# A change to a kernel

A Trainium2 kernel in raw Bass. Each change is traced through the code before it is run; then its result is given, and at the end why.

## The inputs

From the reference program:

~~~python
kernel_name = 'mk_lm_tower_d1_tok_ids2048_r4_aa84c8'
~~~

The reference program's inputs, by name, type and shape:

~~~text
x: int32 [8, 1024]
L0_tok_frequencies: float32 [50257, 64]
L0_tok_phases: float32 [50257, 64]
L0_tok_amplitudes: float32 [50257, 64]
L0_tok_W_proj: float32 [512, 128]
L0_tok_b_proj: float32 [512]
L0_tok_token_bias: float32 [50257, 512]
L0_attn_q_w: float32 [512, 512]
L0_attn_q_b: float32 [512]
L0_attn_k_w: float32 [512, 512]
L0_attn_k_b: float32 [512]
L0_attn_v_w: float32 [512, 512]
L0_attn_v_b: float32 [512]
L0_attn_o_w: float32 [512, 512]
L0_attn_o_b: float32 [512]
L0_ffn_gate_w: float32 [32, 512]
L0_ffn_bias: float32 [32]
L0_ffn_w_gate: float32 [32, 256, 512]
L0_ffn_w_up: float32 [32, 256, 512]
L0_ffn_w_down: float32 [32, 512, 256]
L0_ffn_sg: float32 [256, 512]
L0_ffn_su: float32 [256, 512]
L0_ffn_sd: float32 [512, 256]
~~~

## The kernel

This version passes the check below. Parts that the changes do not touch are left out, as marked.

~~~python
from contextlib import ExitStack
import concourse.bass as bass
from concourse import mybir
F32 = mybir.dt.float32
BF16 = mybir.dt.bfloat16
I32 = mybir.dt.int32
U32 = mybir.dt.uint32
ALU = mybir.AluOpType
ACT = mybir.ActivationFunctionType
AXX = mybir.AxisListType.X
EXP_LN_TABLES = "natural_log_exp_and_others"
P = 128
NB, T = 8, 1024
D = 512
DC = D // P
NF = 64
H, HD = 16, 32
G = H * HD // P
HG = H // G
NT = T // P
E, TOPK, INNER, CAP = 32, 6, 256, 192
MC = INNER // P
HALF = T // 2
SCALE = HD ** -0.5
ROUTED_SCALE = 1.5
LIMIT = 10.0
EPS = 1e-5
NROW = NF * 3 + D
XROW = D + 1 + E
TOKENS = NB * T
SLOT_T = CAP // 2
NEG = -1e30
def wait_from_1(eng, sem, value):
    if isinstance(value, int) and value <= 0:
        return
    eng.wait_ge(sem, value)
def wait_apart(eng, sem, value, passed):
    wait_from_1(eng, sem, value)
    eng.sem_inc(passed, 1)
class Chain:
    def __init__(self, eng, sem, before):
        self.eng, self.sem, self.before, self.n = eng, sem, before, 0
    def done(self, instruction):
        instruction.then_inc(self.sem, 1)
        self.n += 1
    def wait(self):
        wait_from_1(self.eng, self.sem, self.before + self.n)
    def wait_apart(self, passed):
        wait_apart(self.eng, self.sem, self.before + self.n, passed)
TWO_PI = 6.283185307179586
ROUND = 12582912.0
# ... lines 52 to 54 left out
PI_BELOW = 3.1415925
def embed(nc, io, dram):
    with ExitStack() as ctx:
        def sb(name, shape, dt=F32):
            return ctx.enter_context(nc.sbuf_tensor("e_" + name, shape, dt))
        def sem(name):
            return ctx.enter_context(nc.semaphore("e_" + name))
# ... lines 62 to 89 left out
        ps_wave = [ctx.enter_context(nc.psum_tensor(f"e_ps_wave{p}", [P, 512], F32)) for p in range(2)]
        ps_hid = [ctx.enter_context(nc.psum_tensor(f"e_ps_hid{p}", [P, 512], F32)) for p in range(2)]
        ps_tr = [ctx.enter_context(nc.psum_tensor(f"e_ps_tr{p}", [P, 512], F32)) for p in range(2)]
# ... lines 93 to 116 left out
        DVE_STEPS = 8 + 2 * NT + 1
        N_CONSTS = 9
        TWO = 2
# ... lines 120 to 157 left out
            def gather(pair, p):
                b = pair * 2 + p
                pool.wait_ge(rows_free[p], pair + 1)
                nc.gpsimd.tensor_copy(index[:, p, :], index_all[:, bass.ds(b * NT, NT)]).then_inc(index_done, 1)
                wait_apart(pool, index_done, b + 1, passed)
                for t in range(NT):
                    nc.gpsimd.indirect_dma_start(
                        rows[p][:, t, :], None, io["table"],
                        bass.IndirectOffsetOnAxis(ap=index[:, p, t:t + 1], axis=0)).then_inc(rows_in[p], 16)
            def add_output_bias(pair, p):
                b = pair * 2 + p
                for t in range(NT):
                    pool.wait_ge(normed_done, NT * b + t + 1)
                    nc.gpsimd.tensor_tensor(hidden[p][:, t, :], hidden[p][:, t, :], b_out[:],
                                            ALU.add).then_inc(residual_done, 1)
# ... lines 173 to 239 left out
        def _(act):
            act.sem_inc(waves_t_done, 1)
            act.sem_inc(normed_t_done, TWO)
            with act.Fori(0, NB // 2) as pair:
                for p in range(2):
# ... lines 245 to 250 left out
                    for q in range(2):
                        act.wait_ge(wave_ps_full, 2 * b + q + 1 + TWO)
                        nc.scalar.activation(waves_t[:, 4 * q:4 * q + 4, :],
                                             ps_wave[q][:].rearrange("p (t m) -> p t m", t=4),
                                             ACT.Identity).then_inc(waves_t_done, 1)
                    act.wait_ge(variance_done, b + 1)
                    nc.scalar.activation(deviation[:], deviation[:], ACT.Sqrt, bias=eps[:]).then_inc(deviation_done, 1)
                    act.wait_ge(normed_out[p], 16 * pair + 16)
                    for t in range(NT):
                        act.wait_ge(tr_ps_full, NT * b + t + 5)
                        nc.scalar.activation(normed_t[p][:, :, t * P:(t + 1) * P],
                                             ps_tr[t % 2][:].rearrange("p (c m) -> p c m", c=DC),
                                             ACT.Identity).then_inc(normed_t_done, 1)
        @block.tensor
        def _(pe):
# ... lines 266 to 297 left out
ITEMS = [(half, j, h) for half in range(2) for j in range(NT * (half + 1) // 2) for h in range(HG)]
N_ITEMS = len(ITEMS)
HALF_ITEMS = HG * NT // 2
LAG = 2
N_GROUPS = N_ITEMS // HG
HALF_GROUPS = HALF_ITEMS // HG
FINAL = G * NB
SOFT_LEAST = 2.0 ** -62
N_PROBS = HG + LAG
PIECES = HALF // P
ROWS = [(i, h, c) for i in range(NT) for h in range(HG) for c in range(1 + (i >= NT // 2))]
FIRST_LATE_ROW = HG * NT // 2
ROWS_FROM, ROWS_TO = 8, 41
MAX_SLOT = 43
N_ROW_USES = len(ROWS) + 2
PROJECTIONS = [("q", 0), ("k", 0), ("q", 1), ("k", 1), ("v", 0), ("v", 1)]
N_PROJ = len(PROJECTIONS)
QUARTERS = 4
Q_SLOTS = 11
# ... lines 317 to 331 left out
        first = 2 if tail else 0
# ... lines 333 to 339 left out
PER_QUARTER = 2 + 2 + 1 + MC + 2 + 1
assert PER_QUARTER * QUARTERS % 2 == 0 and N_PROJ % 2 == 0
def attend(nc, io, dram):
    with ExitStack() as ctx:
        def sb(name, shape, dt=F32):
            return ctx.enter_context(nc.sbuf_tensor("a_" + name, shape, dt))
        def ps(name):
            return ctx.enter_context(nc.psum_tensor("a_" + name, [P, 512], F32))
        def sem(name):
            return ctx.enter_context(nc.semaphore("a_" + name))
# ... lines 350 to 360 left out
        decay = sb("decay", [P, T])
        S2 = 2 * HD + 5
        q_first, k_first = ([sb(f"{n}_first{p}", [P, HG, T], BF16) for p in range(2)] for n in "qk")
        q_second, k_second = ([sb(f"{n}_second{p}", [P, HG, T], BF16) for p in range(2)] for n in "qk")
        normed_t = sb("normed_t", [P, DC, T])
        values = [sb(f"values{p}", [P, NT, HG // 2, 3, HD]) for p in range(2)]
        probs = [sb(f"probs{k}", [P, HALF]) for k in range(N_PROBS)]
        attn_t = sb("attn_t", [P, G, T])
        exact = [sb(f"exact{p}", [P, HALF]) for p in range(2)]
        hi, mid, lo = ([sb(f"{n}{p}", [P, HALF], BF16) for p in range(2)] for n in ("hi", "mid", "lo"))
        row_max = sb("row_max", [P, NT, HG, 2])
        max_cols = sb("max_cols", [P, NT, HG], BF16)
        max_rows = sb("max_rows", [P, T], BF16)
        unused = max_rows.rearrange("p (k t) -> p k t", k=2)
        sum_inv = sb("sum_inv", [P, HALF])
        hidden = [sb(f"hidden{j}", [P, D]) for j in range(2)]
        rows = [sb(f"rows{p}", [P, 2, XROW]) for p in range(2)]
# ... lines 378 to 395 left out
        ps_rows = [ps(f"ps_rows{k}") for k in range(2)]
        ps_scores = [ps(f"ps_scores{k}") for k in range(2)]
        ps_heads = [ps(f"ps_heads{k}") for k in range(2)]
        ps_dense = [ps(f"ps_dense{k}") for k in range(2)]
        consts_in, consts_made = sem("consts_in"), sem("consts_made")
        normed_in = sem("normed_in")
        dense_full = [sem(f"dense_full{k}") for k in range(2)]
        dense_free = [sem(f"dense_free{k}") for k in range(2)]
        hi_done, rest_done, mid_done, lo_done = (sem(n) for n in ("hi_done", "rest_done", "mid_done", "lo_done"))
        q_parts_out, k_parts_out = sem("q_parts_out"), sem("k_parts_out")
        stacks_in = [sem(f"stacks_in{k}") for k in range(2)]
        rows_full, rows_done, max_done, max_rows_in = (
            sem(n) for n in ("rows_full", "rows_done", "max_done", "max_rows_in"))
        scores_full, exp_done, attn_added = (
            sem(n) for n in ("scores_full", "exp_done", "attn_added"))
        heads_taken, sums_inverted, heads_done = sem("heads_taken"), sem("sums_inverted"), sem("heads_done")
        hidden_in = [sem(f"hidden_in{j}") for j in range(2)]
        out_stored = [sem(f"out_stored{j}") for j in range(2)]
        tail_step = sem("tail_step")
        var_done, rstd_log, rstd_guessed, normed_done = (
            sem(n) for n in ("var_done", "rstd_log", "rstd_guessed", "normed_done"))
        gate_e_done, inner_done = sem("gate_e_done"), sem("inner_done")
        minus_abs_done, soft_e_done, soft_ln_done, soft_done, root_log, root_guessed = (
            sem(n) for n in ("minus_abs_done", "soft_e_done", "soft_ln_done", "soft_done", "root_log", "root_guessed"))
        counted, placed, scattered, rows_free = (sem(n) for n in ("counted", "placed", "scattered", "rows_free"))
        passed = sem("passed")
        consts = [(q_w, "q_w"), (k_w, "k_w"), (v_w, "v_w"), (o_w, "o_w"), (sg, "sg"), (su, "su"), (sd, "sd"),
                  (router_w, "router_w"), (q_b, "q_b"), (k_b, "k_b"), (router_b, "router_b"),
                  (ident, "c_ident"), (experts_row, "c_experts"), (token, "c_token"), (decay, "c_decay")]
        before_f = probs[0][:, 0:P]
        query_rows_f = attn_t[2 * HD:S2, 0, :]
        key_rows_f = attn_t[2 * HD:S2, 1, :]
        N_CONSTS = len(consts) + 3
        N_MADE = 3
        FREE = 16
        PART_READS = 16 * 6
        SCATTERS = 16 * 2 * TOPK
        TAIL_STEPS = 47
        def dense_before(s, tails, n):
            return N_PROJ // 2 * (s + 1) + PER_QUARTER * QUARTERS // 2 * tails + n // 2
        def shape(n):
            half, j, h = ITEMS[n]
            i0 = max(half * HALF, j * P)
            return half, j, h, i0, (half + 1) * HALF - i0
        def row_items(n):
            k = N_ROWS_PER(n), N_ROWS_PER(n + 1)
            return range(*k)
        def N_ROWS_PER(n):
            return min(max(n - ROWS_FROM, 0), ROWS_TO - ROWS_FROM) * len(ROWS) // (ROWS_TO - ROWS_FROM)
        def row_shape(k):
            i, h, c = ROWS[k]
            return i, h, c, c * HALF, min((i + 1) * P, (c + 1) * HALF) - c * HALF
        def number_of(uses, kind, arg):
            return next(n for slot in uses for k, a, n in slot if (k, a) == (kind, arg))
        block = ctx.enter_context(nc.Block())
        @block.sync
        def _(sp):
# ... lines 453 to 460 left out
            def load_normed(b):
                sp.dma_start(normed_t[:], dram["normed_t"][b]).then_inc(normed_in, 16)
            def write_parts(s, p, k):
                cols = slice(k // 2 * HALF, (k // 2 + 1) * HALF)
                parts, order, done = ((dram["q_parts"], (mid, hi, lo), q_parts_out) if k % 2 == 0 else
                                      (dram["k_parts"], (lo, hi, mid, hi), k_parts_out))
                wait_apart(sp, stacks_in[k // 2], PART_READS * (s - 1), passed)
                wait_from_1(sp, lo_done, 4 * s + k + 1)
                for n, src in enumerate(order):
                    sp.dma_start(parts[p, :, n, :, cols], src[k % 2][:]).then_inc(done, 16)
            def read_stacks(s, p, k):
                cols = slice(k // 2 * HALF, (k // 2 + 1) * HALF)
                if k % 2 == 0:
                    src = dram["q_parts"][p].rearrange("h n d t -> (n d) h t")
                    wait_apart(sp, q_parts_out, 16 * 3 * (2 * s + k // 2 + 1), passed)
                    moves = ((q_first, 0, 0), (q_first, 2 * HD, 0), (q_second, 0, HD))
                else:
                    src = dram["k_parts"][p].rearrange("h n d t -> (n d) h t")
# ... lines 479 to 481 left out
                for dst, to, at in moves:
                    sp.dma_start(dst[p][to:to + 2 * HD, :, cols], src[at:at + 2 * HD, :, cols]).then_inc(stacks_in[k // 2], 16)
            def stacks(s, p):
                write_parts(s, p, 0)
                write_parts(s, p, 1)
                for k in (2, 3):
                    read_stacks(s, p, k - 2)
                    write_parts(s, p, k)
                read_stacks(s, p, 2)
                read_stacks(s, p, 3)
            def move_maxima(s, p):
                wait_from_1(sp, rows_done, N_ROW_USES * (s + 1))
                for h in range(HG):
                    sp.dma_start(k_second[p][2 * HD:2 * HD + 1, h, :],
                                 max_rows[h:h + 1, :]).then_inc(max_rows_in, 16)
            def load_hidden(b, q, j):
                wait_from_1(sp, out_stored[j], FREE + 16 * (QUARTERS * b + q))
                rows_of = slice((2 * q + j) * P, (2 * q + j + 1) * P)
                sp.dma_start(hidden[j][:], dram["hidden"][b, rows_of, :]).then_inc(hidden_in[j], 16)
            def store_out(s, b, q, j, uses):
                n = number_of(uses, "down", (q, j))
                sp.wait_ge(dense_free[n % 2], dense_before(s, b, n) + 1)
                rows_of = slice((2 * q + j) * P, (2 * q + j + 1) * P)
                sp.dma_start(out_rows[b, rows_of, :], hidden[j][:]).then_inc(out_stored[j], 16)
            def tail(s, b, q, uses):
                for j in range(2):
                    store_out(s, b, q, j, uses)
                if q + 1 < QUARTERS:
                    for j in range(2):
                        load_hidden(b, q + 1, j)
            def step(s, g, p, b=None, last=False, tail_b=None):
                uses = plan(not last, tail_b is not None)
                if tail_b is not None:
                    for j in range(2):
                        load_hidden(tail_b, 0, j)
                if not last:
                    stacks(s + 1, 1 - p)
                if g == 2 and b is not None:
                    sp.wait_ge(dense_full[1], dense_before(s, b, 0) + N_PROJ // 2)
                    load_normed(b + 1)
                if tail_b is not None:
                    for q in range(QUARTERS - 1):
                        tail(s, tail_b, q, uses)
                if not last:
                    move_maxima(s + 1, 1 - p)
                if tail_b is not None:
                    tail(s, tail_b, QUARTERS - 1, uses)
# ... lines 529 to 546 left out
        def _(pool):
# ... lines 548 to 554 left out
            def split(s, k):
                pool.wait_ge(hi_done, 4 * s + k + 1)
                wait_from_1(pool, mid_done, 4 * s + k)
                wait_from_1(pool, lo_done, 4 * s + k)
                nc.gpsimd.tensor_tensor(exact[k % 2][:], exact[k % 2][:], hi[k % 2][:], ALU.subtract).then_inc(rest_done, 1)
                pool.wait_ge(mid_done, 4 * s + k + 1)
                nc.gpsimd.tensor_tensor(lo[k % 2][:], exact[k % 2][:], mid[k % 2][:], ALU.subtract).then_inc(lo_done, 1)
            def scatter(b, q):
                wait_apart(pool, placed, QUARTERS * b + q + 1, passed)
                for j in range(2):
                    for k in range(TOPK):
                        nc.gpsimd.indirect_dma_start(
                            slot_rows, bass.IndirectOffsetOnAxis(ap=place_i[q % 2][:, j, k:k + 1], axis=0), rows[q % 2][:, j, :],
                            None, bounds_check=E * CAP - 1, oob_is_err=False).then_inc(scattered, 16)
            def scatter_through(b, q):
                pool.wait_ge(scattered, SCATTERS * (QUARTERS * b + q + 1))
                pool.sem_inc(rows_free, 1)
            def step(s, last=False, tail_b=None):
                uses = plan(not last, tail_b is not None)
                for n in range(N_ITEMS):
                    for kind, arg, _ in uses[n]:
                        if kind in ("q", "k"):
                            split(s + 1, 2 * arg + (kind == "k"))
                    if tail_b is not None and n > 0 and n % Q_SLOTS == 0:
                        q = n // Q_SLOTS - 1
                        if q > 0:
                            scatter_through(tail_b, q - 1)
                        scatter(tail_b, q)
                if tail_b is not None:
                    scatter_through(tail_b, QUARTERS - 1)
            for k in range(4):
# ... lines 586 to 597 left out
        def _(act):
# ... lines 599 to 602 left out
            def take_projection(s, g, k, bank, before):
                wait_from_1(act, lo_done, 4 * s + k - 1)
                act.wait_ge(dense_full[bank], before + 1)
                bias, scale = (q_b, SCALE) if k % 2 == 0 else (k_b, 1.0)
                nc.scalar.activation(exact[k % 2][:], ps_dense[bank][:], ACT.Identity, bias=bias[:, g:g + 1],
                                     scale=scale).then_inc(dense_free[bank], 1)
            def soften(s, n):
                width = shape(n)[4]
                if n % HG == LAG:
                    wait_from_1(act, attn_added, N_GROUPS * s + n // HG)
                act.wait_ge(scores_full, N_ITEMS * s + n + 1)
                nc.scalar.activation(probs[n % N_PROBS][:, 0:width], ps_scores[n % 2][:, 0:width],
                                     ACT.Exp).then_inc(exp_done, 1)
            def take_heads(s, g, half, groups, waits=()):
                wait_from_1(act, heads_done, 2 * s + half)
                for semaphore, value in waits:
                    act.wait_ge(semaphore, value)
                act.wait_ge(attn_added, groups)
                for h in range(HG):
                    own, other = slice(h * HD, (h + 1) * HD), slice((h ^ 1) * HD, ((h ^ 1) + 1) * HD)
                    nc.scalar.activation(sum_inv[own, :], ps_heads[h % 2][other, :], ACT.Identity)
                    taken = nc.scalar.activation(attn_t[own, g, half * HALF:(half + 1) * HALF], ps_heads[h % 2][own, :],
                                                 ACT.Identity)
                taken.then_inc(heads_taken, 1)
            def guess_rstd(x):
                act.wait_ge(var_done, x + 1)
                nc.scalar.activation(rstd[:], variance[:], ACT.Ln).then_inc(rstd_log, 1)
                act.wait_ge(rstd_log, x + 1)
                nc.scalar.activation(rstd[:], rstd[:], ACT.Exp, scale=-0.5).then_inc(rstd_guessed, 1)
            def take_turned(j, bank, before):
                act.wait_ge(dense_full[bank], before + 1)
                nc.scalar.activation(rows_t[:, :, j * P:(j + 1) * P],
                                     ps_dense[bank][:].rearrange("p (c m) -> p c m", c=DC),
                                     ACT.Identity).then_inc(dense_free[bank], 1)
            def soften_gate(x, m, bank, before):
                wait_from_1(act, inner_done, MC * x + m)
                act.wait_ge(dense_full[bank], before + 1)
                nc.scalar.activation(gate_e[:], ps_dense[bank][:, 0:2 * P], ACT.Exp, scale=-1.0).then_inc(gate_e_done, 1)
            def soft_plus(x):
                act.wait_ge(minus_abs_done, x + 1)
                nc.scalar.activation(soft_e[:], minus_abs[:], ACT.Exp).then_inc(soft_e_done, 1)
                act.wait_ge(soft_e_done, x + 1)
                nc.scalar.activation(soft_ln[:], soft_e[:], ACT.Ln, bias=1.0).then_inc(soft_ln_done, 1)
            def guess_root(x):
                act.wait_ge(soft_done, x + 1)
                nc.scalar.activation(score[:], soft[:], ACT.Ln).then_inc(root_log, 1)
                act.wait_ge(root_log, x + 1)
                nc.scalar.activation(score[:], score[:], ACT.Exp, scale=0.5).then_inc(root_guessed, 1)
            def dense(s, g, tails, slot, tail_b):
                for kind, arg, n in slot:
# ... lines 653 to 659 left out
                    x = tail_b * QUARTERS + q
                    if kind == "out" and j == 1:
                        guess_rstd(x)
                    elif kind == "turn":
# ... lines 664 to 666 left out
                    elif kind == "up":
                        soften_gate(x, j, bank, before)
                        if j == 0:
                            guess_root(x)
            def step(s, g, tails, first=False, last=False, tail_b=None):
                uses = plan(not last, tail_b is not None)
                for n in range(N_ITEMS):
                    soften(s, n)
                    if n == LAG - 1 and not first:
                        waits = [(dense_full[k], dense_before(s, tails, 0)) for k in range(2)] if g == 1 else ()
                        take_heads(s - 1, (g - 1) % G, 1, N_GROUPS * s, waits)
                    if n == HALF_ITEMS + LAG - 1:
                        waits = ()
                        if tail_b is not None:
                            n_out = number_of(uses, "out", (1, 1))
                            waits = [(dense_full[n_out % 2], dense_before(s, tails, n_out) + 1)]
                        take_heads(s, g, 0, N_GROUPS * s + HALF_GROUPS, waits)
                    dense(s, (g + 1) % G, tails, uses[n], tail_b)
            for k, (kind, half) in enumerate(PROJECTIONS[:4]):
                take_projection(0, 0, 2 * half + (kind == "k"), k % 2, k // 2)
            step(0, 0, 0, first=True)
            with act.Fori(0, NB - 1) as b:
                for g in (1, 2, 3):
                    step(b * G + g, g, b)
                step(b * G + G, 0, b, tail_b=b)
            for g in (1, 2, 3):
                step((NB - 1) * G + g, g, NB - 1, last=(g == G - 1))
            take_heads(FINAL - 1, G - 1, 1, N_GROUPS * FINAL)
            for slot in plan(False, True):
                dense(FINAL - 1, 0, NB - 1, slot, NB - 1)
        @block.vector
        def _(dve):
# ... lines 699 to 702 left out
            for p in range(2):
                for h in range(HG):
                    nc.vector.tensor_copy(q_second[p][2 * HD:S2, h, :], query_rows_f)
                    last_copy = nc.vector.tensor_copy(k_second[p][2 * HD:S2, h, :], key_rows_f)
            last_copy.then_inc(consts_made, 1)
            dve.wait_ge(consts_made, N_MADE)
            def split(s, k, bank, before):
                done = q_parts_out if k % 2 == 0 else k_parts_out
                dve.wait_ge(dense_free[bank], before + 1)
                wait_from_1(dve, done, (3 if k % 2 == 0 else 4) * 16 * (2 * s + k // 2))
                nc.vector.tensor_copy(hi[k % 2][:], exact[k % 2][:]).then_inc(hi_done, 1)
                dve.wait_ge(rest_done, 4 * s + k + 1)
                nc.vector.tensor_copy(mid[k % 2][:], exact[k % 2][:]).then_inc(mid_done, 1)
            def take_values(s, g, p, half, bank, before):
                wait_from_1(dve, attn_added, N_GROUPS * (s - 1))
                dve.wait_ge(dense_full[bank], before + 1)
                pairs = ps_dense[bank][:].rearrange("p (t h m) -> p t h m", h=2, m=HD)
                into = values[p][:, half * NT // 2:(half + 1) * NT // 2].rearrange("p t w k m -> p (t w) k m")[:, :, 0:3:2, :]
                nc.vector.tensor_copy(into, pairs).then_inc(dense_free[bank], 1)
            def row_maximum(s, k):
                i, h, c, j0, width = row_shape(k)
                if k == 0:
                    wait_apart(dve, max_done, s, passed)
                    wait_from_1(dve, max_rows_in, 16 * HG * s)
                wait_apart(dve, rows_full, N_ROW_USES * s + k + 1, passed)
                at = T - P - i * P + j0
                nc.vector.tensor_tensor_reduce(unused[:, k % 2, 0:width], ps_rows[k % 2][:, 0:width],
                                               decay[:, at:at + width], 1.0, NEG, ALU.add, ALU.max,
                                               row_max[:, i, h, c:c + 1]).then_inc(rows_done, 1)
            def maxima(s):
                dve.wait_ge(rows_done, N_ROW_USES * s + len(ROWS))
                nc.vector.tensor_tensor(max_cols[:], row_max[:, :, :, 0], row_max[:, :, :, 1], ALU.max).then_inc(max_done, 1)
                wait_from_1(dve, max_rows_in, 16 * HG * s)
                for k in range(2):
                    dve.wait_ge(rows_full, N_ROW_USES * s + len(ROWS) + k + 1)
                    nc.vector.tensor_copy(max_rows[0:HG, k * HALF:(k + 1) * HALF], ps_rows[k][0:HG, :]).then_inc(rows_done, 1)
            def divide_heads(s, g, half, piece):
                cols = slice(piece * P, (piece + 1) * P)
                heads = attn_t[:, g, half * HALF + piece * P:half * HALF + (piece + 1) * P]
                dve.wait_ge(heads_taken, 2 * s + half + 1)
                nc.vector.reciprocal(sum_inv[:, cols], sum_inv[:, cols]).then_inc(sums_inverted, 1)
                dve.wait_ge(sums_inverted, PIECES * (2 * s + half) + piece + 1)
                instruction = nc.vector.tensor_tensor(heads, heads, sum_inv[:, cols], ALU.mult)
                if piece == PIECES - 1:
                    instruction.then_inc(heads_done, 1)
            def add_residual(x, j, bank, before, chain):
                dve.wait_ge(hidden_in[j], 16 * (x + 1))
                dve.wait_ge(dense_full[bank], before + 1)
                nc.vector.tensor_tensor(hidden[j][:], ps_dense[bank][:], hidden[j][:], ALU.add).then_inc(dense_free[bank], 1)
                dve.wait_ge(dense_free[bank], before + 1)
                chain.done(nc.vector.bn_stats(stats[:, j, :], hidden[j][:]))
                chain.wait_apart(passed)
                chain.done(nc.vector.bn_aggr(moments[:, j, :], stats[:, j, :]))
                if j == 1:
                    chain.wait()
                    nc.vector.tensor_scalar(variance[:], moments[:, :, 1], EPS, None, ALU.add).then_inc(var_done, 1)
# ... lines 759 to 772 left out
            def soft_parts(x, bank, before, chain):
                logits = ps_dense[bank][:, 0:2 * E].rearrange("p (j e) -> p j e", j=2)
                dve.wait_ge(dense_full[bank], before + 1)
                chain.done(nc.vector.tensor_scalar(plus[:], logits, 0.0, None, ALU.max))
                nc.vector.tensor_scalar(minus_abs[:], logits, 0.0, None, ALU.min).then_inc(dense_free[bank], 1)
                chain.wait()
                dve.wait_ge(dense_free[bank], before + 1)
                nc.vector.tensor_tensor(minus_abs[:], minus_abs[:], plus[:], ALU.subtract).then_inc(minus_abs_done, 1)
            def soft_sum(x, chain):
# ... lines 782 to 784 left out
                chain.done(nc.vector.scalar_tensor_tensor(soft[:], soft_w[:], 1.0, soft_e[:], ALU.subtract, ALU.subtract))
                chain.done(nc.vector.reciprocal(soft_w[:], soft_w[:]))
                chain.wait()
                chain.done(nc.vector.tensor_tensor(soft[:], soft[:], soft_w[:], ALU.mult))
# ... lines 789 to 795 left out
            def choose(x, chain):
                dve.wait_ge(root_guessed, x + 1)
                chain.done(nc.vector.reciprocal(soft_w[:], score[:]))
                chain.wait()
                chain.done(nc.vector.tensor_tensor(soft_w[:], soft_w[:], soft[:], ALU.mult))
# ... lines 801 to 832 left out
            def find_places(x, x_rows, bank, before, chain):
# ... lines 834 to 842 left out
                chain.wait()
                chain.done(nc.vector.reciprocal(total_inv[:], total[:]))
                chain.done(nc.vector.tensor_scalar(over[:], place[:], float(CAP), float(E * CAP), ALU.is_ge, ALU.mult))
                chain.done(nc.vector.scalar_tensor_tensor(place[:], top_f[:, :, 0:TOPK], float(CAP), place[:],
# ... lines 847 to 856 left out
            def gate(x, m, bank, before, chain):
                g, u = ps_dense[bank][:, 0:2 * P], ps_dense[bank][:, 2 * P:4 * P]
                dve.wait_ge(gate_e_done, MC * x + m + 1)
                chain.done(nc.vector.tensor_scalar(gate_e[:], gate_e[:], 1.0, None, ALU.add))
                chain.wait()
                chain.done(nc.vector.reciprocal(gate_e[:], gate_e[:]))
                chain.wait()
                chain.done(nc.vector.tensor_tensor(gate_e[:], g, gate_e[:], ALU.mult))
                chain.wait()
                nc.vector.tensor_tensor(gate_e[:], u, gate_e[:], ALU.mult).then_inc(dense_free[bank], 1)
                dve.wait_ge(dense_free[bank], before + 1)
                nc.vector.tensor_scalar(inner_t[:, m, :], gate_e[:], LIMIT, -LIMIT, ALU.min, ALU.max).then_inc(inner_done, 1)
            def add_shared(j, bank, before):
                dve.wait_ge(dense_full[bank], before + 1)
                nc.vector.tensor_tensor(hidden[j][:], ps_dense[bank][:], hidden[j][:], ALU.add).then_inc(dense_free[bank], 1)
            def dense(s, g, p, tails, slot, tail_b, chains):
                for kind, arg, n in slot:
# ... lines 874 to 881 left out
                    x = tail_b * QUARTERS + q
                    if kind == "out" and j == 0:
                        chains[q] = Chain(dve, tail_step, x * TAIL_STEPS)
                    chain = chains[q]
# ... lines 886 to 896 left out
                        add_shared(j, bank, before)
                    elif kind == "place":
                        find_places(x, q % 2, bank, before, chain)
                        assert chain.n == TAIL_STEPS, chain.n
            def tail_slot(n, tail_b, chains):
                if tail_b is not None and n % Q_SLOTS == 2 and n // Q_SLOTS < QUARTERS:
                    q = n // Q_SLOTS
                    normalise(tail_b * QUARTERS + q, q % 2, chains[q])
            def step(s, g, p, tails, first=False, last=False, tail_b=None):
                uses = plan(not last, tail_b is not None)
                chains = {}
                for n in range(N_ITEMS):
                    if not last:
                        for k in row_items(n):
                            row_maximum(s + 1, k)
                    if LAG <= n < LAG + PIECES and not first:
                        divide_heads(s - 1, (g - 1) % G, 1, n - LAG)
                    if HALF_ITEMS + LAG <= n < HALF_ITEMS + LAG + PIECES:
                        divide_heads(s, g, 0, n - HALF_ITEMS - LAG)
                    tail_slot(n, tail_b, chains)
                    dense(s, (g + 1) % G, 1 - p, tails, uses[n], tail_b, chains)
                    if n == MAX_SLOT and not last:
                        maxima(s + 1)
            for k, (kind, half) in enumerate(PROJECTIONS):
                if kind == "v":
                    take_values(0, 0, 0, half, k % 2, k // 2)
                else:
                    split(0, 2 * half + (kind == "k"), k % 2, k // 2)
            for k in range(len(ROWS)):
                row_maximum(0, k)
            maxima(0)
            step(0, 0, 0, 0, first=True)
            with dve.Fori(0, NB - 1) as b:
                for g in (1, 2, 3):
                    step(b * G + g, g, g % 2, b)
                step(b * G + G, 0, 0, b, tail_b=b)
            for g in (1, 2, 3):
                step((NB - 1) * G + g, g, g % 2, NB - 1, last=(g == G - 1))
            for piece in range(PIECES):
                divide_heads(FINAL - 1, G - 1, 1, piece)
            chains = {}
            for n, slot in enumerate(plan(False, True)):
                tail_slot(n, NB - 1, chains)
                dense(FINAL - 1, 0, 0, NB - 1, slot, NB - 1, chains)
        @block.tensor
        def _(pe):
            pe.wait_ge(consts_in, 16 * N_CONSTS)
            pe.wait_ge(consts_made, N_MADE)
            def project(s, g, kind, half, bank, before):
                wait_from_1(pe, dense_free[bank], before)
                w = {"q": q_w, "k": k_w, "v": v_w}[kind]
                if kind == "v":
                    for t in range(NT // 2):
                        tile = half * NT // 2 + t
                        for c in range(DC):
                            mm = nc.tensor.matmul(ps_dense[bank][:, t * P:(t + 1) * P], normed_t[:, c, tile * P:(tile + 1) * P],
                                                  w[:, c, g * P:(g + 1) * P], start=(c == 0), stop=(c == DC - 1))
                else:
                    for c in range(DC):
                        mm = nc.tensor.matmul(ps_dense[bank][:], w[:, c, g * P:(g + 1) * P],
                                              normed_t[:, c, half * HALF:(half + 1) * HALF],
                                              start=(c == 0), stop=(c == DC - 1))
                mm.then_inc(dense_full[bank], 1)
            def row_scores(s, p, k):
                i, h, c, j0, width = row_shape(k)
                if k == 0:
                    pe.wait_ge(stacks_in[0], PART_READS * (s + 1))
                if k == FIRST_LATE_ROW:
                    pe.wait_ge(stacks_in[1], PART_READS * (s + 1))
                wait_from_1(pe, rows_done, N_ROW_USES * s + k - 1)
                nc.tensor.matmul(ps_rows[k % 2][:, 0:width], k_first[p][:, h, i * P:(i + 1) * P],
                                 q_first[p][:, h, j0:j0 + width], start=True, stop=True).then_inc(rows_full, 1)
            def turn_maxima(s):
                pe.wait_ge(max_done, s + 1)
                for k in range(2):
                    pe.wait_ge(rows_done, N_ROW_USES * s + len(ROWS) + k - 1)
                    for i in range(NT // 2):
                        mm = nc.tensor.matmul(ps_rows[k][0:HG, i * P:(i + 1) * P], max_cols[:, k * NT // 2 + i, :],
                                              ident_b[:], start=True, stop=True)
                    mm.then_inc(rows_full, 1)
            def scores(s, p, n):
                half, j, h, i0, width = shape(n)
                if n == 0:
                    pe.wait_ge(max_rows_in, 16 * HG * (s + 1))
                wait_from_1(pe, exp_done, N_ITEMS * s + n - 1)
                nc.tensor.matmul(ps_scores[n % 2][:, 0:width], q_first[p][:, h, j * P:(j + 1) * P],
                                 k_first[p][:, h, i0:i0 + width], start=True, stop=False)
                if j * P == i0:
                    nc.tensor.matmul(ps_scores[n % 2][:, 0:P], mask_b[:], ident_b[:], start=False, stop=False)
                nc.tensor.matmul(ps_scores[n % 2][:, 0:width], q_second[p][0:S2, h, j * P:(j + 1) * P],
                                 k_second[p][0:S2, h, i0:i0 + width], start=False, stop=True).then_inc(scores_full, 1)
            def attend_group(s, p, m, tails):
                half, j, _, i0, width = shape(m * HG)
                if m == 0:
                    for k in range(2):
                        wait_from_1(pe, dense_free[k], dense_before(s, tails, 0))
                if m in (0, HALF_GROUPS):
                    wait_from_1(pe, heads_taken, 2 * s + half)
                pe.wait_ge(exp_done, N_ITEMS * s + HG * (m + 1))
                at = slice(i0 - half * HALF, i0 - half * HALF + width)
                last_j = (half + 1) * NT // 2 - 1
                for h in (0, 2, 1, 3):
                    strip = slice(h // 2 * 2 * HD, (h // 2 + 1) * 2 * HD)
                    mm = nc.tensor.matmul(ps_heads[h % 2][strip, at], values[p][:, j, h // 2, h % 2:h % 2 + 2, :], probs[(m * HG + h) % N_PROBS][:, 0:width],
                                          start=(j == 0), stop=(j == last_j))
                mm.then_inc(attn_added, 1)
            def out_project(b, q, j, bank, before):
                wait_from_1(pe, dense_free[bank], before)
                pe.wait_ge(heads_done, 2 * G * b + 2 * G - (1 if q < QUARTERS // 2 else 0))
                tile = 2 * q + j
                for g in range(G):
                    mm = nc.tensor.matmul(ps_dense[bank][:], attn_t[:, g, tile * P:(tile + 1) * P], o_w[:, g, :],
                                          start=(g == 0), stop=(g == G - 1))
                mm.then_inc(dense_full[bank], 1)
            def turn(x, x_rows, j, bank, before):
                wait_from_1(pe, dense_free[bank], before)
                pe.wait_ge(normed_done, 2 * x + j + 1)
                for c in range(DC):
                    mm = nc.tensor.transpose(ps_dense[bank][:, c * P:(c + 1) * P], rows[x_rows][:, j, c * P:(c + 1) * P], ident[:])
                mm.then_inc(dense_full[bank], 1)
            def route(bank, before):
                wait_from_1(pe, dense_free[bank], before)
                for j in range(2):
                    for c in range(DC):
                        mm = nc.tensor.matmul(ps_dense[bank][:, j * E:(j + 1) * E], rows_t[:, c, j * P:(j + 1) * P],
                                              router_w[:, c, :], start=(c == 0), stop=(c == DC - 1))
                mm.then_inc(dense_full[bank], 1)
            def up(m, bank, before):
                wait_from_1(pe, dense_free[bank], before)
                for k, w in enumerate((sg, su)):
                    for c in range(DC):
                        mm = nc.tensor.matmul(ps_dense[bank][:, k * 2 * P:(k + 1) * 2 * P], w[:, c, m * P:(m + 1) * P],
                                              rows_t[:, c, :], start=(c == 0), stop=(c == DC - 1))
                mm.then_inc(dense_full[bank], 1)
            def down(x, j, bank, before):
                wait_from_1(pe, dense_free[bank], before)
                pe.wait_ge(inner_done, MC * (x + 1))
                for m in range(MC):
                    mm = nc.tensor.matmul(ps_dense[bank][:], inner_t[:, m, j * P:(j + 1) * P], sd[:, m, :],
                                          start=(m == 0), stop=(m == MC - 1))
                mm.then_inc(dense_full[bank], 1)
            def count_earlier(x, bank, before):
                wait_from_1(pe, dense_free[bank], before)
                pe.wait_ge(counted, x + 1)
                nc.tensor.matmul(ps_dense[bank][:, 0:2 * E], before_b[:], chosen_b[:].rearrange("p j e -> p (j e)"),
                                 start=True, stop=False)
                nc.tensor.matmul(ps_dense[bank][:, 0:2 * E], ones_b[:], counts_b[:].rearrange("p j e -> p (j e)"),
                                 start=False, stop=True).then_inc(dense_full[bank], 1)
            def dense(s, g, tails, uses, slot, tail_b):
                for kind, arg, n in slot:
# ... lines 1047 to 1065 left out
                    elif kind == "place":
                        count_earlier(x, bank, before)
            def step(s, g, p, tails, first=False, last=False, tail_b=None, b_next=None):
                uses = plan(not last, tail_b is not None)
                for n in range(N_ITEMS):
                    items = row_items(n) if not last else ()
                    if b_next is not None and n == 0:
                        pe.wait_ge(normed_in, 16 * (b_next + 1))
                    if n == 0:
                        dense(s, (g + 1) % G, tails, uses, uses[n], tail_b)
                    scores(s, p, n)
                    for k in items:
                        row_scores(s + 1, 1 - p, k)
                    if n % HG == LAG - 1:
                        if n >= HG:
                            attend_group(s, p, n // HG - 1, tails)
                        elif not first:
                            attend_group(s - 1, 1 - p, N_GROUPS - 1, tails)
                    if n > 0:
                        dense(s, (g + 1) % G, tails, uses, uses[n], tail_b)
                    if n == MAX_SLOT and not last:
                        turn_maxima(s + 1)
# ... lines 1088 to 1104 left out
DEEP = 4
def experts(nc, io, dram):
    with ExitStack() as ctx:
        def sb(name, shape, dt=F32):
            return ctx.enter_context(nc.sbuf_tensor("x_" + name, shape, dt))
        def sem(name):
            return ctx.enter_context(nc.semaphore("x_" + name))
# ... lines 1112 to 1121 left out
        ps_turn, ps_y = ([ctx.enter_context(nc.psum_tensor(f"x_{n}{k}", [P, 512], F32)) for k in range(2)]
                         for n in ("ps_turn", "ps_y"))
        ps_up = [[ctx.enter_context(nc.psum_tensor(f"x_ps_up{p}{m}", [P, 512], F32)) for m in range(MC)] for p in range(2)]
# ... lines 1125 to 1131 left out
        def for_experts(eng, one):
            for p in range(DEEP):
                one(p, p, p)
            with eng.Fori(1, E // DEEP - 1) as four:
                for p in range(DEEP):
                    one(four * DEEP + p, p, None)
            for p in range(DEEP):
                one(E - DEEP + p, p, E - DEEP + p)
        block = ctx.enter_context(nc.Block())
        @block.sync
        def _(sp):
            sp.dma_start(ident[:], io["c_ident"]).then_inc(ident_in, 16)
            def load(e, p, known):
                wait_from_1(sp, turn_full, 2 * (e - DEEP + 1))
                wait_from_1(sp, marks_done, e - DEEP + 1)
                sp.dma_start(rows[p][:], dram["slots"][e].rearrange("(j p) x -> p j x", p=SLOT_T)).then_inc(rows_in[p], 16)
                wait_from_1(sp, up_full, MC * (e - DEEP + 1))
                sp.dma_start(w_gate[p][:], io["w_gate"][e]).then_inc(up_in[p], 16)
                sp.dma_start(w_up[p][:], io["w_up"][e]).then_inc(up_in[p], 16)
                wait_from_1(sp, down_full, 2 * (e - DEEP + 1))
                sp.dma_start(w_down[p][:], io["w_down"][e]).then_inc(down_in[p], 16)
            for_experts(sp, load)
        @block.tensor
        def _(pe):
            def turn(e, p, times):
                pe.wait_ge(rows_in[p], 16 * times)
                for j in range(2):
                    wait_from_1(pe, rows_t_done, 2 * (e - 1) + j + 1)
                    for c in range(DC):
                        mm = nc.tensor.transpose(ps_turn[j][:, c * SLOT_T:(c + 1) * SLOT_T],
                                                 rows[p][:, j, c * P:(c + 1) * P], ident[0:SLOT_T, 0:SLOT_T])
                    mm.then_inc(turn_full, 1)
            def up(e, p, times):
                pe.wait_ge(rows_t_done, 2 * (e + 1))
                pe.wait_ge(up_in[p], 32 * times)
                for m in range(MC):
                    wait_from_1(pe, inner_done, MC * (e - 2) + m + 1)
                    for k, w in enumerate((w_gate[p], w_up[p])):
                        for c in range(DC):
                            mm = nc.tensor.matmul(ps_up[p % 2][m][:, k * CAP:(k + 1) * CAP], w[:, c, m * P:(m + 1) * P],
                                                  rows_t[p % 2][:, c, :], start=(c == 0), stop=(c == DC - 1))
                    mm.then_inc(up_full, 1)
            def down(e, p, times):
                pe.wait_ge(down_in[p], 16 * times)
                pe.wait_ge(inner_done, MC * (e + 1))
                for j in range(2):
                    wait_from_1(pe, y_done, 2 * (e - 1) + j + 1)
                    for m in range(MC):
                        mm = nc.tensor.matmul(ps_y[j][0:SLOT_T, :], inner_t[p % 2][:, m, j * SLOT_T:(j + 1) * SLOT_T],
                                              w_down[p][:, m, :], start=(m == 0), stop=(m == MC - 1))
                    mm.then_inc(down_full, 1)
            def expert(e, p, known, four):
                if known is None or known + 1 < E:
                    up(e + 1, (p + 1) % DEEP, four + (p + 1) // DEEP + 1)
                if known is None or known + 2 < E:
                    turn(e + 2, (p + 2) % DEEP, four + (p + 2) // DEEP + 1)
                down(e, p, four + 1)
# ... lines 1189 to 1200 left out
        def _(act):
            act.preload_act_table_set(EXP_LN_TABLES)
            def take_turned(e, p):
                for j in range(2):
                    act.wait_ge(turn_full, 2 * e + j + 1)
                    nc.scalar.activation(rows_t[p % 2][:, :, j * SLOT_T:(j + 1) * SLOT_T],
                                         ps_turn[j][:, 0:DC * SLOT_T].rearrange("p (c m) -> p c m", c=DC),
                                         ACT.Identity).then_inc(rows_t_done, 1)
            def soften(e, p):
                for m in range(MC):
                    wait_from_1(act, inner_done, MC * (e - 1) + m + 1)
                    act.wait_ge(up_full, MC * e + m + 1)
                    nc.scalar.activation(gate_e[m][:], ps_up[p % 2][m][:, 0:CAP], ACT.Exp, scale=-1.0).then_inc(gate_e_done, 1)
            def expert(e, p, known):
                if known is None or known + 1 < E:
                    soften(e + 1, p + 1)
                if known is None or known + 2 < E:
                    take_turned(e + 2, p)
# ... lines 1219 to 1224 left out
            def take_marks(e, p, times):
                dve.wait_ge(rows_in[p], 16 * times)
                wait_from_1(dve, added, 32 * (e - DEEP + 1))
                nc.vector.tensor_copy(weight[p][:].unsqueeze(2), rows[p][:, :, bass.ds(D + 1 + e, 1)])
                nc.vector.tensor_copy(index[p][:], rows[p][:, :, D]).then_inc(marks_done, 1)
# ... lines 1230 to 1244 left out
            def weigh(e, p):
                dve.wait_ge(marks_done, e + 1)
                for j in range(2):
                    dve.wait_ge(down_full, 2 * e + j + 1)
                    nc.vector.tensor_scalar(y[p][:, j, :], ps_y[j][0:SLOT_T, :], weight[p][:, j:j + 1], None,
                                            ALU.mult).then_inc(y_done, 1)
            def expert(e, p, known, four):
                if known is None or known + 1 < E:
                    take_marks(e + 1, (p + 1) % DEEP, four + (p + 1) // DEEP + 1)
                    gate(e + 1, p + 1)
                weigh(e, p)
# ... lines 1256 to 1265 left out
        def _(pool):
            def add(e, p, known):
                wait_apart(pool, y_done, 2 * (e + 1), passed)
                wait_apart(pool, added, 32 * e, passed)
                for j in range(2):
                    nc.gpsimd.indirect_dma_start(
                        io["out"], bass.IndirectOffsetOnAxis(ap=index[p][:, j:j + 1], axis=0), y[p][:, j, :],
                        None, compute_op=ALU.add).then_inc(added, 16)
            for_experts(pool, add)
            pool.wait_ge(added, 32 * E)
def build(nc, io):
    dram = {
        "hidden": nc.dram_tensor("d_hidden", (NB, T, D), F32, kind="Internal").ap(),
        "normed_t": nc.dram_tensor("d_normed_t", (NB, P, DC, T), F32, kind="Internal").ap(),
        "slots": nc.dram_tensor("d_slots", (E, CAP, XROW), F32, kind="Internal").ap(),
        "q_parts": nc.dram_tensor("d_q_parts", (2, HG, 3, HD, T), BF16, kind="Internal").ap(),
        "k_parts": nc.dram_tensor("d_k_parts", (2, HG, 4, HD, T), BF16, kind="Internal").ap(),
    }
    embed(nc, io, dram)
    attend(nc, io, dram)
    experts(nc, io, dram)
# ... lines 1287 to 1289 left out
    def rows(v):
        return np.ascontiguousarray(np.broadcast_to(v, (P,) + v.shape))
    def chunked(w):
        return np.ascontiguousarray(w.T.reshape(w.shape[1] // P, P, w.shape[0]).transpose(1, 0, 2))
    def chunked3(w):
        n, o, i = w.shape
        return np.ascontiguousarray(w.transpose(0, 2, 1).reshape(n, i // P, P, o).transpose(0, 2, 1, 3))
# ... lines 1297 to 1327 left out
def kernel(**inputs):
    import concourse.bacc as bacc
    from concourse.bass_utils import run_bass_kernel_spmd
    nc = bacc.Bacc("TRN2", target_bir_lowering=False, num_devices=1)
    arrays = layout(inputs)
    io = {name: nc.dram_tensor(name, v.shape, mybir.dt.from_np(v.dtype), kind="ExternalInput").ap()
          for name, v in arrays.items()}
    io["out"] = nc.dram_tensor("out", (TOKENS + CAP, D), F32, kind="ExternalOutput").ap()
    build(nc, io)
    result = run_bass_kernel_spmd(nc, [arrays], core_ids=[0])
    return result.results[0]["out"][:TOKENS].reshape(NB, T, D)
~~~

## The check

Each version is built for the chip and then run in the instruction-level simulator with its race detector on. The run must end, and the outputs must be finite and agree with the reference within bounds. A version can fail by a data race, a semaphore race, a deadlock, NaN or inf, wrong values, a read of memory that it has not written, or a refusal by the build. The simulator fills memory that was never written with NaN and refuses most reads of bytes that still belong to an earlier tile.

## Change 1, to the kernel above

~~~diff
--- before.py
+++ after.py
@@ -408,7 +408,8 @@
             sem(n) for n in ("rows_full", "rows_done", "max_done", "max_rows_in"))
         scores_full, exp_done, attn_added = (
             sem(n) for n in ("scores_full", "exp_done", "attn_added"))
-        heads_taken, sums_inverted, heads_done = sem("heads_taken"), sem("sums_inverted"), sem("heads_done")
+        heads_taken, sums_taken, sums_inverted, heads_done = (
+            sem(n) for n in ("heads_taken", "sums_taken", "sums_inverted", "heads_done"))
         hidden_in = [sem(f"hidden_in{j}") for j in range(2)]
         out_stored = [sem(f"out_stored{j}") for j in range(2)]
         tail_step = sem("tail_step")
@@ -618,11 +619,10 @@
                 for semaphore, value in waits:
                     act.wait_ge(semaphore, value)
                 act.wait_ge(attn_added, groups)
+                into = attn_t[:, g, half * HALF:(half + 1) * HALF]
                 for h in range(HG):
-                    own, other = slice(h * HD, (h + 1) * HD), slice((h ^ 1) * HD, ((h ^ 1) + 1) * HD)
-                    nc.scalar.activation(sum_inv[own, :], ps_heads[h % 2][other, :], ACT.Identity)
-                    taken = nc.scalar.activation(attn_t[own, g, half * HALF:(half + 1) * HALF], ps_heads[h % 2][own, :],
-                                                 ACT.Identity)
+                    own = slice(h * HD, (h + 1) * HD)
+                    taken = nc.scalar.activation(into[own, :], ps_heads[h % 2][own, :], ACT.Identity)
                 taken.then_inc(heads_taken, 1)
             def guess_rstd(x):
                 act.wait_ge(var_done, x + 1)
@@ -736,11 +736,19 @@
                 for k in range(2):
                     dve.wait_ge(rows_full, N_ROW_USES * s + len(ROWS) + k + 1)
                     nc.vector.tensor_copy(max_rows[0:HG, k * HALF:(k + 1) * HALF], ps_rows[k][0:HG, :]).then_inc(rows_done, 1)
+            def take_sums(s, half, groups):
+                wait_from_1(dve, heads_done, 2 * s + half)
+                dve.wait_ge(attn_added, groups)
+                for h in range(HG):
+                    own, other = slice(h * HD, (h + 1) * HD), slice((h ^ 1) * HD, ((h ^ 1) + 1) * HD)
+                    taken = nc.vector.tensor_copy(sum_inv[own, :], ps_heads[h % 2][other, :])
+                taken.then_inc(sums_taken, 1)
             def divide_heads(s, g, half, piece):
                 cols = slice(piece * P, (piece + 1) * P)
                 heads = attn_t[:, g, half * HALF + piece * P:half * HALF + (piece + 1) * P]
+                dve.wait_ge(sums_taken, 2 * s + half + 1)
+                nc.vector.reciprocal(sum_inv[:, cols], sum_inv[:, cols]).then_inc(sums_inverted, 1)
                 dve.wait_ge(heads_taken, 2 * s + half + 1)
-                nc.vector.reciprocal(sum_inv[:, cols], sum_inv[:, cols]).then_inc(sums_inverted, 1)
                 dve.wait_ge(sums_inverted, PIECES * (2 * s + half) + piece + 1)
                 instruction = nc.vector.tensor_tensor(heads, heads, sum_inv[:, cols], ALU.mult)
                 if piece == PIECES - 1:
@@ -909,6 +917,10 @@
                     if not last:
                         for k in row_items(n):
                             row_maximum(s + 1, k)
+                    if n == LAG and not first:
+                        take_sums(s - 1, 1, N_GROUPS * s)
+                    if n == HALF_ITEMS + LAG:
+                        take_sums(s, 0, N_GROUPS * s + HALF_GROUPS)
                     if LAG <= n < LAG + PIECES and not first:
                         divide_heads(s - 1, (g - 1) % G, 1, n - LAG)
                     if HALF_ITEMS + LAG <= n < HALF_ITEMS + LAG + PIECES:
@@ -932,6 +944,7 @@
                 step(b * G + G, 0, 0, b, tail_b=b)
             for g in (1, 2, 3):
                 step((NB - 1) * G + g, g, g % 2, NB - 1, last=(g == G - 1))
+            take_sums(FINAL - 1, 1, N_GROUPS * FINAL)
             for piece in range(PIECES):
                 divide_heads(FINAL - 1, G - 1, 1, piece)
             chains = {}
@@ -992,6 +1005,7 @@
                         wait_from_1(pe, dense_free[k], dense_before(s, tails, 0))
                 if m in (0, HALF_GROUPS):
                     wait_from_1(pe, heads_taken, 2 * s + half)
+                    wait_from_1(pe, sums_taken, 2 * s + half)
                 pe.wait_ge(exp_done, N_ITEMS * s + HG * (m + 1))
                 at = slice(i0 - half * HALF, i0 - half * HALF + width)
                 last_j = (half + 1) * NT // 2 - 1
~~~

### Trace

1. Hunks in order.
   - Semaphore line: adds `sums_taken`.
   - `take_heads` (ACT): drops the four copies of `ps_heads[h % 2][other, :]` into `sum_inv`. The four `own` copies into `attn_t` and the increment of `heads_taken` stay.
   - New `take_sums` (DVE): four `tensor_copy` from the two `ps_heads` banks into `sum_inv`, the last one incrementing `sums_taken`.
   - `divide_heads`: the reciprocal now waits on `sums_taken`; the `heads_taken` wait moves behind it.
   - `step` (DVE): calls at n = LAG and n = HALF_ITEMS + LAG; one more call after the last step.
   - `attend_group` (PE): an added wait on `sums_taken`.

2. Constants. HD = 32, HG = 4, NT = 8. Half 0 has 4·4 = 16 items and half 1 has 8·4 = 32, so N_ITEMS = 48, HALF_ITEMS = 16, N_GROUPS = 12, HALF_GROUPS = 4 and PIECES = 4. The DVE calls fall at n = 2 and n = 18.

3. Can ACT and DVE collide in a PSUM bank? Both are released by the same `attn_added` value, and neither waits for the other's copies.
   - ACT reads `ps_heads[h % 2][own, :]`. h = 0: bank 0, partitions 0-31. h = 1: bank 1, 32-63. h = 2: bank 0, 64-95. h = 3: bank 1, 96-127.
   - DVE reads `ps_heads[h % 2][other, :]`. h = 0: bank 0, 32-63. h = 1: bank 1, 0-31. h = 2: bank 0, 96-127. h = 3: bank 1, 64-95.
   - In bank 0 ACT has quadrants 0 and 2, and DVE has 1 and 3. In bank 1 ACT has 1 and 3, and DVE has 0 and 2. No pair shares a bank and quadrant, whatever the relative timing.
   
   The Trainium skill's page "PSUM — Partial Sum Buffer" puts the collision at bank × 32-partition quadrant, and reports different quadrants of one bank running clean. The set of pairs is disjoint, so this closes by that page.

4. Does DVE read finished sums? `dve.wait_ge(attn_added, groups)` takes N_GROUPS·s for the previous step's half 1 and N_GROUPS·s + 4 for half 0, the same values that ACT takes. For s = 0, half 0, the value is 4, which is groups m = 0 to 3 (j = 0 to 3), the whole of half 0. For s = 1 at n = 2 it is 12, all groups of step 0. The increment is on the group's last matmul, and matmuls complete in program order according to the skill's TensorE page. The sums are complete.

5. Can PE overwrite a bank while DVE still reads it? The first group of each half waits `sums_taken >= 2s + half`.
   - s = 0, m = 0: value 0, nothing to wait for, since no read precedes it.
   - s = 0, m = 4: value 1, reached only by `take_sums(0, 0, 4)`.
   - s = 1, m = 0: value 2, reached only by `take_sums(0, 1, 12)`.
   - s = 31, m = 4: value 63, reached by `take_sums(31, 0, ...)`.
   
   ACT's reads are held by the retained wait on `heads_taken`. The increment sits on the last of four copies, and the DVE queue is strict FIFO. Both readers are covered.

6. Is `sum_inv` safe now that DVE alone touches it? The copies wait `heads_done >= 2s + half`, which is incremented on the piece 3 multiply of the previous half. At s = 0, half 0, it is 0; for (0, 1) it is 1, made at n = 21 of step 0; for (1, 0) it is 2, made at n = 5 of step 1. So every reader of the old contents has finished. The reciprocal reads bytes just written on the same engine, and the skill warns that a same-engine read-after-write needs a semaphore. `dve.wait_ge(sums_taken, 2 * s + half + 1)` is that wait: after (0, 0) it needs 1, after (0, 1) 2, after (31, 1) 64. The four copies cover all 128 partitions and all 512 columns before the first reciprocal. No NaN bytes remain.

7. Did moving the `heads_taken` wait expose `attn_t`? The multiply still follows both `heads_taken >= 2s + half + 1` and `sums_inverted >= 4(2s + half) + piece + 1`. For (0, 1), piece 2 these are 2 and 7. The reciprocal touches only `sum_inv`, so it does not need ACT. ACT still waits `heads_done` and its `waits` on `dense_full` before overwriting `attn_t` that `out_project` reads. DVE's copies write no `attn_t`, so they need none of the `waits` on `dense_full`.

8. Can the new PE wait close a cycle? PE needs `sums_taken >= 2s` at n = 5 (m = 0) and `2s + 1` at n = 21 (m = 4).
   - DVE's call at n = 2 needs group 11 of step s − 1, which PE issues at n = 1, plus `heads_done >= 2s − 1`, made by DVE at n = 21 of the step before.
   - DVE's call at n = 18 needs group 3, which PE issues at n = 17, and `heads_done >= 2s`, made by DVE at n = 5.
   - DVE work before n = 18 uses slots 0 to 17 and the row items of those slots, which PE issues before n = 21. Before n = 2 only slots 0 and 1 stand, with no row items as ROWS_FROM = 8.
   - Old `divide_heads` at n = 2 and 18 waited for `heads_taken`, itself behind the same `attn_added` value, so DVE gained no later dependency.
   
   `plan`, `normalise` and part of `dense` are partly left out; the printed handlers pair each slot's producer and consumer, and show no need for PE beyond the slot. `normalise` comes after `take_sums` at n = 2. No cycle appears on the printed lines.

9. Last trips. After step 31, `take_sums(31, 1, 384)` needs `heads_done >= 63`, made at n = 21 of that step, and `attn_added >= 384`, which ACT's final `take_heads` also takes. Its PE issuer is in left-out lines. It brings `sums_taken` to 64, which the four divides need. Counts balance over 32 steps.

10. Operands. `tensor_copy` takes one fp32 PSUM input and writes fp32 SBUF; starts 0, 32, 64 and 96 with 32 partitions. Input and output quadrants differ. The VectorE page restricts two SBUF inputs in different quadrants, and here there is one input from PSUM; the start-quadrant difference between input and output appears there only as a hold condition. Widths are 512 on both sides. `sums_taken` has one incrementing engine and no clear, and every wait on it is for a cumulative count.

11. Weighing: no fault found. The riskiest new access is the simultaneous ACT and DVE reading of both `ps_heads` banks, closed by `own` and `other` naming different quadrants with the same `h % 2`. Next is PE's overwrite, closed by `wait_from_1(pe, sums_taken, 2 * s + half)`. The forecast is a pass, with the residual risk in a stricter per-bank reading of collisions.

Verdict before the run: it passes the check (chance of passing: 88 in 100).

### Result

The version passed the check. It also gave the right result on a Trainium2 chip.

## Why change 1 passed

A near version failed with a data race:

~~~text
RaceCondition: Single-core race (core 0)
WRITE(a_attn_t) without proper synchronization with prior op WRITE(a_attn_t) which is Activation instruction #132, but this WRITE is only synchronized with Activation instructions through #129.
Prior Instruction I-2574 : ACT Activation wait:S[a_attn_added]>=4 out=[dt.float32@a_attn_t_set:[[4096, 128], [1, 512]]] in=[dt.float32@a_ps_heads0_set:[[512, 128], [1, 512]], 0, 1, 0] func=ActivationFunctionType.Identity 
Current Instruction I-2575 : ACT Activation out=[dt.float32@a_attn_t_set+131072:[[4096, 32], [1, 512]]] in=[dt.float32@a_ps_heads1_set+16384:[[512, 32], [1, 512]], 0, 1, 0] func=ActivationFunctionType.Identity 
~~~

From that version to this one:

~~~diff
--- before.py
+++ after.py
@@ -621,8 +621,7 @@
                 act.wait_ge(attn_added, groups)
                 into = attn_t[:, g, half * HALF:(half + 1) * HALF]
-                nc.scalar.activation(into, ps_heads[0][:], ACT.Identity)
-                for h in (1, 3):
+                for h in range(HG):
                     own = slice(h * HD, (h + 1) * HD)
-                    taken = nc.scalar.activation(into[own, :], ps_heads[1][own, :], ACT.Identity)
+                    taken = nc.scalar.activation(into[own, :], ps_heads[h % 2][own, :], ACT.Identity)
                 taken.then_inc(heads_taken, 1)
             def guess_rstd(x):
~~~

The likeliest places to break are ACT's writes to `attn_t` and ACT and DVE reading both `ps_heads` banks at once.

In the passing version `own = slice(h * HD, (h + 1) * HD)` gives four ACT copies writing partitions 0-31, 32-63, 64-95 and 96-127, so no two overlap and none needs a wait on another.

The near version copied all 128 partitions from `ps_heads[0]`, then wrote 32-63 and 96-127 again from `ps_heads[1]`. The message names that pair: I-2574 writes `[4096, 128]`. I-2575 starts at +131072 = 32 · 4096, partition 32, which is `h = 1`. It has no wait, and is synchronized only through ACT instruction #129, while the prior write is #132. The rule comes from the message: issue order on ACT did not order the overlapping writes.

The same loop also keeps ACT on quadrants 0 and 2 of bank 0 and 1 and 3 of bank 1, while `take_sums` reads the complements. The skill's PSUM page sets collisions by bank × quadrant. The near version's full read of bank 0 likely also met DVE on quadrants 1 and 3; no message shows that.

PE's reuse of the banks is held by `wait_from_1(pe, sums_taken, 2 * s + half)`.

The trace in hindsight. The forecast was right. Step 3 decided it: disjoint quadrants in each bank, recounted correct.

Step 10 is false: "the start-quadrant difference between input and output appears there only as a hold condition". The skill's held() compares an input with `R[m]` and the output with `W[m]`, values left by earlier instructions; it never compares an input with its own output.

The near version's fault, overlapping ACT writes to `attn_t`, was not tested. Step 3 lists the same partitions only as reads, and step 7 looks only at DVE and ACT's waits.

Steps 8 and 9 rest partly on left-out lines (`plan`, `normalise`, `dense`, the final PE issuer). The result settles their doubt about a cycle in the simulator. The right result on the chip agrees with the per-quadrant reading of collisions.

To carry over. When PSUM evacuation copies are split between ACT and DVE or merged into a wider copy, list bank, quadrants and destination partitions of every copy: copies on different engines must not share a bank × quadrant at once, and overlapping writes on ACT need a wait or an explicit drain between them.
